# A change to a kernel

A Trainium2 kernel in raw Bass. Each change is traced through the code before it is run; then its result is given, and at the end why.

## The inputs

From the reference program:

~~~python
kernel_name = 'mk_vit_tower_d1_tok_img768_r4_e442e7'
~~~

The reference program's inputs, by name, type and shape:

~~~text
x: float32 [64, 3, 224, 224]
L0_tok_W: float32 [192, 768]
L0_tok_b: float32 [192]
L0_attn_qkv_w: float32 [576, 192]
L0_attn_qkv_b: float32 [576]
L0_attn_ln_g: float32 [192]
L0_attn_ln_b: float32 [192]
L0_ffn_W1: float32 [8, 768, 192]
L0_ffn_b1: float32 [8, 768]
L0_ffn_W2: float32 [8, 192, 768]
L0_ffn_b2: float32 [8, 192]
L0_ffn_Wr1: float32 [192, 192]
L0_ffn_br1: float32 [192]
L0_ffn_Wr2: float32 [8, 192]
L0_ffn_br2: float32 [8]
~~~

## The kernel

This version passes the check below. Parts that the changes do not touch are left out, as marked.

~~~python
from contextlib import ExitStack
import concourse.bass as bass
from concourse import mybir
F32 = mybir.dt.float32
F16 = mybir.dt.float16
BF16 = mybir.dt.bfloat16
U32 = mybir.dt.uint32
ALU = mybir.AluOpType
ACT = mybir.ActivationFunctionType
AX = mybir.AxisListType
P = 128
IMAGES = 64
TOKENS = 196
DIM = 192
HI = DIM - P
PATCH_DIM = 768
PCH = PATCH_DIM // P
HEADS = 12
HEAD_DIM = 16
HG = 4
GROUPS = HEADS // HG
ROWS = 2 * HEAD_DIM
HALF = TOKENS // 2
PAIR = 2
PAIRS = IMAGES // PAIR
COLS = PAIR * TOKENS
TILES = PAIR * 2
STEPS = GROUPS * PAIR
ALL_STEPS = PAIRS * STEPS
BETA = 0.2
# ... lines 31 to 36 stand in the diff
BODIES = PAIRS // BODY_PAIRS
DRAIN = 3
EXPERTS = 8
HIDDEN = 768
FCH = HIDDEN // P
UNITS = FCH // 2
GT = 256
GTILES = GT // P
FGROUPS = IMAGES * TOKENS // GT
EU = EXPERTS * UNITS
LAG = 2
MID = 4
GATE_BLOCKS = 3
STAGES = 4
def wait(eng, sem, value):
    if not isinstance(value, int) or value > 0:
        eng.wait_ge(sem, value)
class Step:
    def __init__(self, body, kk, ahead):
# ... lines 56 to 60 left out
        self.odd = k % 2
        self.group = k % GROUPS
        self.image = (k // GROUPS) % PAIR
        self.first = k % STEPS == 0
        self.before = body + (k // STEPS) // 2
# ... lines 66 to 71 left out
        self.before = body + k // 2
# ... lines 73 to 81 left out
def attention_phase(nc, x_t, w_tok, w_qk_a, w_qk_b, w_v_a, w_v_b, b_tok, b_qk, b_v, ln_cols, row_consts, ident_in,
                    h_dram, att_dram):
    ctx = ExitStack()
    with ctx:
        def sb(name, shape, dt=F32):
            return ctx.enter_context(nc.sbuf_tensor(name, shape, dt))
        def ps(name, shape, dt=F32):
            return ctx.enter_context(nc.psum_tensor(name, shape, dt))
        def sem(name):
            return ctx.enter_context(nc.semaphore(name))
        wtok = sb("wtok", [P, PCH, DIM])
        wtok_h = sb("wtok_h", [P, PCH, DIM], F16)
        wtok_l = sb("wtok_l", [P, PCH, DIM], F16)
        wqk_a = sb("wqk_a", [P, 2 * GROUPS, P])
        wqk_b = sb("wqk_b", [P, 2 * GROUPS, P])
        wv_a = sb("wv_a", [P, DIM])
        wv_b = sb("wv_b", [P, DIM])
        wqk_ah = sb("wqk_ah", [P, 2 * GROUPS, P], BF16)
        wqk_al = sb("wqk_al", [P, 2 * GROUPS, P], BF16)
        wqk_bh = sb("wqk_bh", [P, 2 * GROUPS, P], BF16)
        wqk_bl = sb("wqk_bl", [HI, 2 * GROUPS, P], BF16)
        wv_ah = sb("wv_ah", [P, DIM], BF16)
        wv_al = sb("wv_al", [P, DIM], BF16)
        wv_bh = sb("wv_bh", [P, DIM], BF16)
        wv_bl = sb("wv_bl", [HI, DIM], BF16)
        btok = sb("btok", [HALF, DIM])
        bqk = sb("bqk", [P, 2 * GROUPS])
        bq_scaled = sb("bq_scaled", [P, GROUPS])
        bv = sb("bv", [HALF, DIM])
# ... lines 111 to 118 stand in the diff
        spacer = sb("spacer", [HALF, 1])
        x_buf = [sb(f"x_buf{i}", [P, PCH, COLS]) for i in range(2)]
        x_hi = sb("x_hi", [P, PCH, COLS], F16)
        x_lo = sb("x_lo", [P, PCH, COLS], F16)
        h_buf = sb("h_buf", [HALF, TILES, DIM])
        stats = sb("stats", [HALF, TILES, 6])
        meanvar = sb("meanvar", [HALF, TILES, 2])
        var_eps = [sb(f"var_eps{i}", [HALF, TILES]) for i in range(2)]
        rstd = sb("rstd", [HALF, TILES])
        centred = sb("centred", [HALF, TILES, DIM])
        xn = sb("xn", [HALF, TILES, 2, P])
        xt_a = sb("xt_a", [P, COLS])
        xt_b = sb("xt_b", [P, COLS])
        x_ah = sb("x_ah", [P, COLS], BF16)
        x_al = sb("x_al", [P, COLS], BF16)
        x_b = sb("x_b", [P, COLS], BF16)
        padded = sb("padded", [P, 2 * GROUPS * PAIR, PW])
        beside = sb("beside", [P, 2 * GROUPS * PAIR, TOKENS])
# ... lines 137 to 148 stand in the diff
        att = [sb(f"att{i}", [HALF, TILES, DIM]) for i in range(2)]
        s_bank = [ps(f"s_bank{i}", [P, 2, 256]) for i in range(2)]
        t_bank = [ps(f"t_bank{i}", [P, 2, 256]) for i in range(2)]
        o_bank = ps("o_bank", [P, 512])
# ... lines 153 to 159 stand in the diff
        x_in = [sem(f"x_in{i}") for i in range(2)]
        wtok_split = sem("wtok_split")
        x_hi_ready = sem("x_hi_ready")
        x_lo_ready = [sem(f"x_lo_ready{i}") for i in range(2)]
        p_ready = [sem(f"p_ready{i}") for i in range(2)]
        h_ready = sem("h_ready")
        h_stored = sem("h_stored")
        stats_ready = sem("stats_ready")
        meanvar_ready = sem("meanvar_ready")
        var_ready = sem("var_ready")
        rstd_ready = sem("rstd_ready")
        centred_ready = sem("centred_ready")
        xn_ready = sem("xn_ready")
        xt_a_ready = sem("xt_a_ready")
        xt_b_ready = sem("xt_b_ready")
        x_high = sem("x_high")
        x_split = sem("x_split")
# ... lines 177 to 186 left out
        max_hi_ready = sem("max_hi_ready")
        max_parts_ready = sem("max_parts_ready")
        max_tr_ready = sem("max_tr_ready")
        max_rows_ready = sem("max_rows_ready")
        t_ready = sem("t_ready")
        probs_ready = sem("probs_ready")
        o_ready = sem("o_ready")
        mixed_ready = sem("mixed_ready")
        back_ready = sem("back_ready")
        recip_ready = sem("recip_ready")
        att_ready = sem("att_ready")
        att_stored = [sem(f"att_stored{i}") for i in range(2)]
        LOADS = [(wqk_a, w_qk_a), (wqk_b, w_qk_b), (wv_a, w_v_a), (wv_b, w_v_b), (btok, b_tok),
                 (bqk, b_qk), (bv, b_v), (lnc, ln_cols), (rowc, row_consts), (ident, ident_in)]
        STACKED = 16 * 3 * HG
        USES = 6
        def patch_uses(u):
# ... lines 204 to 210 stand in the diff
            def load_x(pr):
                if pr.there:
                    if not isinstance(pr.u, int) or pr.u >= 2:
                        sp.wait_ge(p_ready[1], patch_uses(pr.u - 2))
                    sp.dma_start(x_buf[pr.q][:], x_t[bass.ds(pr.u, 1)].rearrange("o p c n -> (o p) c n")
                                 ).then_inc(x_in[pr.q], 16)
            def stack(pr, which):
                if pr.there:
                    dst = (q_stack, k_stack)[which][pr.q]
                    tiles = slice(which * GROUPS * PAIR, (which + 1) * GROUPS * PAIR)
                    for part, ready, blocks in ((qk_hi, hi_ready, ((0, 2), (0, 1))[which]),
                                                (qk_lo, lo_ready, ((1,), (2,))[which])):
                        sp.wait_ge(ready, 2 * pr.u + which + 1)
                        for r in blocks:
                            for hh in range(HG):
                                sp.dma_start(dst[32 * r:32 * r + 32, hh::HG, :],
                                             part[32 * hh:32 * hh + 32, tiles, :].rearrange(
                                                 "p (g i) n -> p g (i n)", i=PAIR)
# ... lines 229 to 239 left out
            def step(body, kk):
                k = kk % STEPS
                if kk == -1:
                    sp.dma_start(wtok[:], w_tok).then_inc(wtok_in, 16)
                    load_x(Pair(0, 0, 0))
                    for dst, src in LOADS:
                        sp.dma_start(dst[:], src).then_inc(weights_in, 16)
# ... lines 247 to 265 left out
        def _(pe):
            pe.wait_ge(wtok_split, 2)
            def project_patches(pr, half, c):
                if pr.there:
                    if c == 0:
                        wait(pe, padded_ready, 2 * GROUPS * (pr.u - 1) + 5 + half)
                    tile = 2 * half + c
                    pe.wait_ge(x_lo_ready[half], 2 * pr.u + c + 1)
                    tokens = slice(tile * HALF, (tile + 1) * HALF)
# ... lines 275 to 282 left out
            def claim(pr, n):
                if n < 2:
                    wait(pe, v_ready, PAIR * (pr.u - 1) + n + 1)
                elif n < 4:
                    pe.wait_ge((xt_a_ready, xt_b_ready)[n - 2], pr.u + 1)
                else:
                    pe.wait_ge(padded_ready, 2 * GROUPS * pr.u + n - 3)
                return p_bank[n % 2], p_ready[n % 2]
            def transpose_xn(pr, n):
                if pr.there:
# ... lines 293 to 295 left out
                    for c in range(TILES):
                        last = nc.tensor.transpose(bank[:, c * HALF:(c + 1) * HALF], xn[:, c, n, :],
                                                   ident[0:HALF, 0:HALF])
                    last.then_inc(ready, 1)
            def project_qk(pr, i):
                if pr.there:
# ... lines 302 to 304 left out
                    out = bank[:, 0:COLS]
# ... lines 306 to 310 left out
            def project_v(pr, im, tiles):
                if pr.there and tiles[0] == 0:
                    if isinstance(pr.u, int) and pr.u == PAIRS - 1:
                        pe.wait_ge(padded_ready, 2 * GROUPS * pr.u + 5 + im)
                    else:
                        pe.wait_ge(h_ready, 2 * (pr.u + 1) + im + 1)
                if pr.there:
                    for c in tiles:
                        t0 = (2 * im + c) * HALF
                        tokens = slice(t0, t0 + HALF)
# ... lines 321 to 325 left out
                        last = nc.tensor.matmul(out, x_b[0:HI, tokens], wv_bl[:], start=False, stop=True)
                    if c == 1:
                        last.then_inc(p_ready[im], 1)
            def transpose_back(st):
                if st.there:
                    pe.wait_ge(mixed_ready, st.s + 1)
                    pe.wait_ge(max_rows_ready, min(st.s + 3, ALL_STEPS) if isinstance(st.s, int) else st.s + 3)
                    wait(pe, att_ready, st.s)
                    for u in range(2):
                        last = nc.tensor.transpose(m_bank[0:HALF, u * P:(u + 1) * P],
                                                   mixed[st.odd][:, u * HALF:(u + 1) * HALF], ident[:])
                    last.then_inc(back_ready, 1)
            def head_cols(st, u=None):
                t0 = st.image * TOKENS + (0 if u is None else u * HALF)
                return slice(t0, t0 + (TOKENS if u is None else HALF))
            def scores(st, heads):
                if st.there:
                    if st.first and heads[0] == 0:
                        pe.wait_ge(q_stacked, (st.pair + 1) * STACKED)
                        pe.wait_ge(k_stacked, (st.pair + 1) * STACKED)
                    for hh in heads:
                        head = HG * st.group + hh
# ... lines 348 to 355 stand in the diff
                    if heads[0] == 0:
                        pe.wait_ge(max_rows_ready, st.s + 1)
                    for hh in heads:
                        head = HG * st.group + hh
# ... lines 360 to 370 stand in the diff
                    pe.wait_ge(probs_ready, HG * (st.s + 1))
                    if st.first:
                        pe.wait_ge(v_ready, PAIR * (st.pair + 1))
                    wait(pe, mixed_ready, st.s)
                    for v in range(2):
                        for hh in range(HG):
                            last = nc.tensor.matmul(o_bank[32 * hh:32 * hh + 32, 0:TOKENS],
                                                    v_buf[st.q][:, 2 * st.image + v, HG * st.group + hh, :],
                                                    probs[st.odd][:, hh, v, :], start=(v == 0), stop=(v == 1))
                    last.then_inc(o_ready, 1)
            def transpose_max(st):
                if st.there:
                    pe.wait_ge(max_parts_ready, st.s + 1)
                    wait(pe, att_ready, st.s - 2)
                    for u in range(2):
                        last = nc.tensor.transpose(max_tr[:, u, 0:HALF], max_parts[st.odd][:, u, :],
                                                   ident16[0:HALF, 0:HALF])
                    last.then_inc(max_tr_ready, 1)
# ... lines 389 to 411 left out
                elif k == 4:
                    transpose_xn(Pair(body, kk, 2), 1)
                elif k == 5:
                    project_qk(Pair(body, kk, 2), 2)
            def fill_pipeline():
                first, second = Pair(0, 0, 0), Pair(0, 0, 1)
                for pr in (first, second):
                    for half in range(2):
                        for c in range(2):
                            project_patches(pr, half, c)
                    if pr is first:
                        pe.wait_ge(weights_in, 16 * len(LOADS))
                        pe.wait_ge(consts_set, CONSTS)
                    else:
                        project_v(first, 0, (0, 1))
                        project_v(first, 1, (0, 1))
                    transpose_xn(pr, 0)
# ... lines 429 to 434 stand in the diff
                transpose_back(Step(body, kk, -2))
                scores(Step(body, kk, 1), (0, 1))
                scores_less_max(Step(body, kk, 0), (0, 1))
                mix(Step(body, kk, -1))
                scores(Step(body, kk, 1), (2, 3))
                scores_less_max(Step(body, kk, 0), (2, 3))
                if kk >= 0:
                    before_max(body, kk)
                transpose_max(Step(body, kk, 1))
                if kk >= 0:
                    after_max(body, kk)
            run_bodies(pe, step)
        @block.vector
        def _(dve):
            dve.wait_ge(wtok_in, 16)
            nc.vector.tensor_scalar(wtok_h[:], wtok[:], W_SCALE, None, ALU.mult).then_inc(wtok_split, 1)
            dve.wait_ge(wtok_split, 1)
            nc.vector.scalar_tensor_tensor(wtok_l[:], wtok[:], W_SCALE, wtok_h[:], ALU.mult, ALU.subtract
                                           ).then_inc(wtok_split, 1)
            def split_patches(pr, tile):
                if pr.there:
                    cols = slice(tile * HALF, (tile + 1) * HALF)
                    dve.wait_ge(x_hi_ready, TILES * pr.u + tile + 1)
                    nc.vector.tensor_tensor(x_lo[:, :, cols], x_buf[pr.q][:, :, cols], x_hi[:, :, cols], ALU.subtract
                                            ).then_inc(x_lo_ready[0], 1)
            for tile in range(2):
                split_patches(Pair(0, 0, 0), tile)
            for i in range(2):
                nc.vector.memset(v_buf[i][:], 0.0).then_inc(consts_set, 1)
                nc.vector.memset(max_parts[i][:], 0.0).then_inc(consts_set, 1)
            nc.vector.memset(padded[:], 0.0).then_inc(consts_set, 1)
            nc.vector.memset(minus_half[:], -0.5).then_inc(consts_set, 1)
            nc.vector.memset(one_eps[:], 1.0 + EPS).then_inc(consts_set, 1)
            nc.vector.memset(eps_sq[:], EPS * EPS).then_inc(consts_set, 1)
            dve.wait_ge(consts_set, 8)
# ... lines 470 to 478 stand in the diff
            parts = ((wqk_a, wqk_ah, wqk_al, P), (wqk_b, wqk_bh, wqk_bl, HI), (wv_a, wv_ah, wv_al, P),
                     (wv_b, wv_bh, wv_bl, HI))
            for whole, high, low, n in parts:
                nc.vector.tensor_copy(high[:], whole[:]).then_inc(consts_set, 1)
            dve.wait_ge(consts_set, CONSTS - 4)
            for whole, high, low, n in parts:
                nc.vector.tensor_tensor(low[:], whole[0:n], high[0:n], ALU.subtract).then_inc(consts_set, 1)
            def row_maxima(st, heads):
                if st.there:
                    for hh in heads:
                        dve.wait_ge(s_ready, HG * st.s + hh + 1)
                        nc.vector.reduce_max(row_max[st.odd][:, :, hh:hh + 1], s_bank[hh % 2][0:HALF, :, 0:TOKENS],
                                             AX.X).then_inc(max_ready, 1)
            def split_maxima(st):
# ... lines 493 to 503 stand in the diff
                    wait(dve, att_ready, st.s)
                    if st.first:
                        wait(dve, att_stored[st.q], 16 * st.before)
                    nc.vector.reciprocal(recip[:], back_tr[:, :, :, HEAD_DIM:HEAD_DIM + 1]).then_inc(recip_ready, 1)
                    dve.wait_ge(recip_ready, st.s + 1)
                    width = HG * HEAD_DIM
                    out = att[st.q][:, 2 * st.image:2 * st.image + 2, st.group * width:(st.group + 1) * width]
                    nc.vector.tensor_tensor(out.rearrange("p u (h d) -> p u h d", h=HG),
                                            back_tr[:, :, :, 0:HEAD_DIM],
                                            recip[:].to_broadcast([HALF, 2, HG, HEAD_DIM]), ALU.mult
                                            ).then_inc(att_ready, 1)
            def take_h(pr, half):
                if pr.there:
                    dve.wait_ge(p_ready[half], patch_uses(pr.u))
                    if half == 0:
                        wait(dve, h_stored, 16 * pr.u)
                        wait(dve, xn_ready, pr.u)
                    h2 = h_buf[:, 2 * half:2 * half + 2, :]
                    nc.vector.scalar_tensor_tensor(
                        h2, p_bank[half][0:HALF, 0:2 * DIM].rearrange("p (c e) -> p c e", c=2), 1.0 / W_SCALE,
                        btok[:].unsqueeze(1).to_broadcast([HALF, 2, DIM]), ALU.mult, ALU.add).then_inc(h_ready, 1)
# ... lines 525 to 535 left out
            def take_xt_a(pr):
                if pr.there:
                    dve.wait_ge(p_ready[0], USES * pr.u + 2)
                    wait(dve, x_split, 4 * pr.u)
                    nc.vector.tensor_scalar(xt_a[:], p_bank[0][:, 0:COLS], lnc[:, 0:1], lnc[:, 1:2], ALU.mult, ALU.add
                                            ).then_inc(xt_a_ready, 1)
            def split_low(pr):
                if pr.there:
                    dve.wait_ge(x_high, 2 * (pr.u + 1))
                    nc.vector.tensor_tensor(x_al[:], xt_a[:], x_ah[:], ALU.subtract).then_inc(x_split, 2)
                    nc.vector.tensor_tensor(x_b[HI:P, :], xt_b[HI:P, :], x_b[HI:P, :], ALU.subtract
                                            ).then_inc(x_split, 2)
            def take_v(pr, im):
                if pr.there:
# ... lines 550 to 553 left out
                    nc.vector.tensor_tensor(
                        out, p_bank[im][0:HALF, 0:2 * DIM].rearrange("p (c h d) -> p c h d", c=2, h=HEADS),
                        bv[:].rearrange("p (h d) -> p h d", h=HEADS).unsqueeze(1)
                        .to_broadcast([HALF, 2, HEADS, HEAD_DIM]), ALU.add).then_inc(v_ready, 1)
            def add_tilde(pr, which):
                if pr.there:
                    tiles = slice(which * GROUPS * PAIR, (which + 1) * GROUPS * PAIR)
                    dve.wait_ge(beside_ready, 2 * pr.u + which + 1)
                    wait(dve, lo_ready, 2 * pr.u + which - 1)
                    nc.vector.scalar_tensor_tensor(qk[:, tiles, :], beside[:, tiles, :], rowc[:, 1:2],
                                                   padded[:, tiles, 1:TOKENS + 1], ALU.mult, ALU.add
# ... lines 565 to 614 left out
        def _(act):
            def high_patches(pr, tile):
                if pr.there:
# ... lines 618 to 621 left out
                    cols = slice(tile * HALF, (tile + 1) * HALF)
                    nc.scalar.copy(x_hi[:, :, cols], x_buf[pr.q][:, :, cols]).then_inc(x_hi_ready, 1)
            for tile in range(TILES):
                high_patches(Pair(0, 0, 0), tile)
            act.wait_ge(weights_in, 16 * len(LOADS))
            act.wait_ge(consts_set, CONSTS)
            def exponentials(st, heads):
                if st.there:
                    if heads[0] == 0:
                        wait(act, o_ready, st.s - 1)
                    for hh in heads:
                        act.wait_ge(t_ready, HG * st.s + hh + 1)
                        nc.scalar.activation(probs[st.odd][:, hh], t_bank[hh % 2][0:HALF, :, 0:TOKENS], ACT.Exp
                                             ).then_inc(probs_ready, 1)
            def copy_mixed(st):
                if st.there:
                    act.wait_ge(o_ready, st.s + 1)
                    wait(act, back_ready, st.s - 1)
                    nc.scalar.copy(mixed[st.odd][:], o_bank[:, 0:TOKENS]).then_inc(mixed_ready, 1)
            def copy_max_rows(st):
# ... lines 642 to 648 stand in the diff
                    wait(act, x_split, 4 * pr.u)
                    nc.scalar.activation(xt_b[:], p_bank[1][:, 0:COLS], ACT.Identity, bias=lnc[:, 3:4],
                                         scale=lnc[:, 2:3]).then_inc(xt_b_ready, 1)
            def split_high(pr):
                if pr.there:
                    act.wait_ge(xt_a_ready, pr.u + 1)
                    nc.scalar.copy(x_ah[:], xt_a[:]).then_inc(x_high, 1)
                    act.wait_ge(xt_b_ready, pr.u + 1)
                    nc.scalar.copy(x_b[:], xt_b[:]).then_inc(x_high, 1)
            def take_qk(pr, i):
                if pr.there:
                    which, n = i // GROUPS, 2 + i
                    if i % GROUPS == 0:
                        wait(act, qk_ready, 2 * pr.u + which - 1)
                    act.wait_ge(p_ready[n % 2], USES * pr.u + 2 + n // 2)
                    out = padded[:, PAIR * i:PAIR * (i + 1), 1:TOKENS + 1]
                    src = p_bank[n % 2][:, 0:COLS].rearrange("p (i n) -> p i n", i=PAIR)
                    if which == 0:
                        ins = nc.scalar.activation(out, src, ACT.Identity, bias=bq_scaled[:, i:i + 1],
                                                   scale=rowc[:, 0:1])
# ... lines 669 to 671 left out
            def take_high(pr, which):
                if pr.there:
                    tiles = slice(which * GROUPS * PAIR, (which + 1) * GROUPS * PAIR)
                    wait(act, t_ready, HG * STEPS * (pr.u - 1))
                    act.wait_ge(qk_ready, 2 * pr.u + which + 1)
                    wait(act, (q_stacked, k_stacked)[which], STACKED * pr.u)
                    nc.scalar.copy(qk_hi[:, tiles, :], qk[:, tiles, :]).then_inc(hi_ready, 1)
            def fill_pipeline():
                for u in range(2):
# ... lines 681 to 686 left out
                    for i in range((2 - u) * GROUPS):
# ... lines 688 to 723 left out
        def _(pool):
            def inverse_deviation(pr):
                if pr.there:
                    pool.wait_ge(meanvar_ready, TILES * (pr.u + 1))
                    wait(pool, rstd_ready, pr.u)
                    nc.gpsimd.tensor_tensor(var_eps[0][:], meanvar[:, :, 1], one_eps[:], ALU.mult
# ... lines 730 to 735 left out
            def layernorm(pr):
                if pr.there:
                    pool.wait_ge(h_ready, 2 * (pr.u + 1))
                    nc.gpsimd.tensor_tensor(centred[:], h_buf[:], meanvar[:, :, 0:1].to_broadcast([HALF, TILES, DIM]),
                                            ALU.subtract).then_inc(centred_ready, 1)
# ... lines 741 to 743 left out
                    for n, f0, c0, nf in ((0, 0, 0, P), (1, P, 0, HI), (1, P, HI, HI)):
                        ins = nc.gpsimd.tensor_tensor(xn[:, :, n, c0:c0 + nf], centred[:, :, f0:f0 + nf],
                                                      rstd[:].unsqueeze(2).to_broadcast([HALF, TILES, nf]), ALU.mult)
                    ins.then_inc(xn_ready, 1)
            def split_patches(pr):
                if pr.there:
                    for tile in (2, 3):
                        cols = slice(tile * HALF, (tile + 1) * HALF)
                        pool.wait_ge(x_hi_ready, TILES * pr.u + tile + 1)
                        nc.gpsimd.tensor_tensor(x_lo[:, :, cols], x_buf[pr.q][:, :, cols], x_hi[:, :, cols],
                                                ALU.subtract).then_inc(x_lo_ready[1], 1)
            def add_beside(pr, which):
                if pr.there:
                    tiles = slice(which * GROUPS * PAIR, (which + 1) * GROUPS * PAIR)
                    pool.wait_ge(padded_ready, 2 * GROUPS * pr.u + GROUPS * (which + 1))
                    wait(pool, qk_ready, 2 * pr.u + which - 1)
                    nc.gpsimd.tensor_tensor(beside[:, tiles, :], padded[:, tiles, 0:TOKENS], padded[:, tiles, 2:PW],
                                            ALU.add).then_inc(beside_ready, 1)
            def take_low(pr, which):
                if pr.there:
                    tiles = slice(which * GROUPS * PAIR, (which + 1) * GROUPS * PAIR)
                    wait(pool, t_ready, HG * STEPS * (pr.u - 1))
                    pool.wait_ge(hi_ready, 2 * pr.u + which + 1)
                    wait(pool, (q_stacked, k_stacked)[which], STACKED * pr.u)
                    nc.gpsimd.tensor_tensor(qk_lo[:, tiles, :], qk[:, tiles, :], qk_hi[:, tiles, :], ALU.subtract
                                            ).then_inc(lo_ready, 1)
            def step(body, kk):
                k = kk % STEPS
# ... lines 772 to 777 stand in the diff
                    add_beside(first, 0)
                    add_beside(first, 1)
                    take_low(first, 0)
                    take_low(first, 1)
                    split_patches(Pair(0, 0, 1))
                    inverse_deviation(Pair(0, 0, 1))
                    layernorm(Pair(0, 0, 1))
                elif k == 0:
                    add_beside(Pair(body, kk, 1), 0)
                    add_beside(Pair(body, kk, 1), 1)
                    take_low(Pair(body, kk, 1), 0)
                elif k == 1:
                    split_patches(Pair(body, kk, 2))
                    take_low(Pair(body, kk, 1), 1)
                elif k == 3:
                    inverse_deviation(Pair(body, kk, 2))
                    layernorm(Pair(body, kk, 2))
            run_bodies(pool, step)
def expert_phase(nc, h_dram, att_dram, w1_a, w1_b, w2, b1, wr1_a, wr1_b, br1, wr2_a, wr2_b, br2, b2, expert_ids,
                 ident_in, b1_parts, out):
    ctx = ExitStack()
    with ctx:
        def sb(name, shape, dt=F32):
            return ctx.enter_context(nc.sbuf_tensor(name, shape, dt))
        def ps(name, shape, dt=F32):
            return ctx.enter_context(nc.psum_tensor(name, shape, dt))
        def sem(name):
            return ctx.enter_context(nc.semaphore(name))
# ... lines 806 to 824 left out
        b2_parts = sb("b2_parts", [GATE_BLOCKS * 32, DIM], F16)
# ... lines 826 to 855 left out
        gate_t = sb("gate_t", [GATE_BLOCKS * 32, GT], F16)
# ... lines 857 to 872 left out
        consts_set = sem("consts_set2")
# ... lines 874 to 876 left out
        meanvar_ready = sem("meanvar_ready2")
        var_ready = sem("var_ready2")
# ... lines 879 to 903 left out
        YU = 1 + EXPERTS
        ROUTE_OPS = 12
        CONSTS = 6
        block = ctx.enter_context(nc.Block())
        def run_groups(eng, group):
            for q in range(2):
                group(0, q)
            with eng.Fori(1, FGROUPS // 2) as body:
                for q in range(2):
                    group(body, q)
            group(FGROUPS // 2, 0)
# ... lines 915 to 919 left out
        def _(sp):
# ... lines 921 to 947 left out
            def group(body, q):
# ... lines 949 to 953 left out
            run_groups(sp, group)
# ... lines 955 to 957 left out
        def _(pe):
            pe.wait_ge(small_in, 16 * len(SMALL))
            def transpose_x(body, q):
                g = 2 * body + q
                if in_range(g):
                    pe.wait_ge(xn_ready, g + 1)
                    wait(pe, routed, ROUTE_OPS * (g - 1) + 1)
                    for b in range(2):
                        for j in range(GTILES):
                            last = nc.tensor.transpose(x_bank[:, b, j * P:(j + 1) * P], xn[:, j, b, :], ident[:])
                    last.then_inc(xt_ps_ready, 1)
            def router_hidden(body, q):
                g = 2 * body + q
                if in_range(g):
                    pe.wait_ge(xt_ready, g + 1)
                    wait(pe, gate_t_ready, g)
                    for b, (f0, nf) in enumerate(((0, P), (P, HI))):
                        nc.tensor.matmul(r_bank[0:nf, b, :], r1_a[:, f0:f0 + nf], xt[:, 0, :], start=True, stop=False)
                        last = nc.tensor.matmul(r_bank[0:nf, b, :], r1_b[:, f0:f0 + nf], xt[0:HI, 1, :], start=False,
                                                stop=True)
                    last.then_inc(r1_ready, 1)
            def router_scores(body, q):
                g = 2 * body + q
                if in_range(g):
                    pe.wait_ge(rh_ready, 2 * (g + 1))
                    pe.wait_ge(xh_ready, 3 * (g + 1))
                    for j in range(GTILES):
                        cols = slice(j * P, (j + 1) * P)
                        nc.tensor.matmul(x_bank[:, 0, j * 8:(j + 1) * 8], rh[:, 0, cols], r2_a[:], start=True,
                                         stop=False)
                        last = nc.tensor.matmul(x_bank[:, 0, j * 8:(j + 1) * 8], rh[0:HI, 1, cols], r2_b[:],
                                                start=False, stop=True)
                    last.then_inc(score_ps_ready, 1)
            def transpose_gates(body, q):
                g = 2 * body + q
                if in_range(g):
                    pe.wait_ge(gate_ready, g + 1)
                    for j in range(GTILES):
                        last = nc.tensor.transpose(r_bank[0:GATE_BLOCKS * 32, 0, j * P:(j + 1) * P],
                                                   gate[q][:, j].rearrange("p r e -> p (r e)"), ident[:])
                    last.then_inc(gate_ps_ready, 1)
            def gated_bias(g, q):
# ... lines 1000 to 1002 left out
                for j in range(GTILES):
                    last = nc.tensor.matmul(bank[:, j, 0:DIM], gate_t[:, j * P:(j + 1) * P], b2_parts[:], start=True,
                                            stop=True)
                last.then_inc(y_bias_ready, 1)
            def hidden(g, q, n):
# ... lines 1008 to 1016 left out
                for c in range(2):
                    f = slice((c0 + c) * P, (c0 + c + 1) * P)
# ... lines 1019 to 1023 left out
                    last = nc.tensor.matmul(o, w1l_b[:, e, f], xe[q][:], start=False, stop=True)
                last.then_inc(mid_ready, 1)
            def project(g, q, n):
# ... lines 1027 to 1032 left out
                for j in range(GTILES):
                    cols = slice(j * P, (j + 1) * P)
                    for c in range(2):
# ... lines 1036 to 1038 left out
                        nc.tensor.matmul(o, mh[n % MID][:, c, cols], w2h[:, e, c0 + c, :], start=first, stop=False,
                                         skip_group_check=True)
                        nc.tensor.matmul(o, mh[n % MID][:, c, cols], w2l[:, e, c0 + c, :], start=False, stop=False,
                                         skip_group_check=True)
                        last = nc.tensor.matmul(o, ml[n % MID][:, c, cols], w2h[:, e, c0 + c, :], start=False,
                                                stop=end, skip_group_check=True)
                last.then_inc(mixed_in, 1)
            def group(body, q):
# ... lines 1047 to 1068 left out
            run_groups(pe, group)
        @block.vector
        def _(dve):
# ... lines 1072 to 1076 left out
            b1_split_op(nc.vector.tensor_tensor(b1_rest[0][:], b1_rows[:], b1_split[:, 0], ALU.subtract), 2)
            b1_split_op(nc.vector.tensor_copy(b1_split[:, 1], b1_rest[0][:]), 3)
            b1_split_op(nc.vector.tensor_tensor(b1_rest[1][:], b1_rest[0][:], b1_split[:, 1], ALU.subtract), 4)
            b1_split_op(nc.vector.tensor_copy(b1_split[:, 2], b1_rest[1][:]), 5)
            for i in range(2):
                nc.vector.memset(xe[i][HI:HI + 3, :], 1.0).then_inc(consts_set, 1)
            nc.vector.memset(minus_half[:], -0.5).then_inc(consts_set, 1)
            nc.vector.memset(eps[:], EPS).then_inc(consts_set, 1)
            for i in range(2):
                nc.vector.memset(gate[i][:], 0.0).then_inc(consts_set, 1)
            def split_low(e):
                i = e % STAGES
                dve.wait_ge(w_hi_ready, 3 * (e + 1))
                nc.vector.tensor_tensor(w1l_a[:, e], stage_a[i][:], w1h_a[:, e], ALU.subtract).then_inc(w1_lo_ready, 1)
                nc.vector.tensor_tensor(w1l_b[0:HI, e], stage_b[i][0:HI], w1h_b[0:HI, e], ALU.subtract
# ... lines 1092 to 1103 left out
            def layernorm(body, q):
                g = 2 * body + q
                if in_range(g):
                    dve.wait_ge(rstd_ready, g + 1)
                    wait(dve, xt_ps_ready, g)
                    for j in range(GTILES):
                        for b, f0, c0, nf in ((0, 0, 0, P), (1, P, 0, HI), (1, P, HI, HI)):
                            last = nc.vector.tensor_scalar(xn[:, j, b, c0:c0 + nf], y_buf[q][:, j, f0:f0 + nf],
                                                           meanvar[:, j, 0:1], rstd[:, j:j + 1],
                                                           ALU.subtract, ALU.mult)
                    last.then_inc(xn_ready, 1)
            def split_x(body, q):
                g = 2 * body + q
                if in_range(g):
# ... lines 1118 to 1120 left out
                    nc.vector.tensor_tensor(xl[q][:], xt[:, 0, :], xh[q][:, 0, :], ALU.subtract).then_inc(xl_ready, 1)
                    low = xh[q][HI:P, 1, :]
                    nc.vector.tensor_tensor(low, xt[HI:P, 1, :], low, ALU.subtract).then_inc(xl_ready, 1)
            def route(body, q):
                g = 2 * body + q
                if in_range(g):
# ... lines 1127 to 1135 left out
                    nc.vector.tensor_tensor(less_top[:], score[:], best[:].to_broadcast([P, GTILES, EXPERTS]),
                                            ALU.subtract).then_inc(routed, 1)
# ... lines 1138 to 1149 left out
            def gates(body, q):
                g = 2 * body + q
                if in_range(g):
                    dve.wait_ge(expd_ready, 4 * g + 1)
                    dve.wait_ge(routed, ROUTE_OPS * (g + 1))
                    nc.vector.tensor_tensor(kept[:], expd[:], chosen[:], ALU.mult).then_inc(expd_ready, 1)
# ... lines 1156 to 1161 left out
                    nc.vector.tensor_tensor(gate[q][:, :, :, 0:EXPERTS], kept[:].unsqueeze(2).to_broadcast(shape),
                                            share[:].unsqueeze(2).to_broadcast(shape), ALU.mult
                                            ).then_inc(gate_ready, 1)
            def gates_low(body, q):
                g = 2 * body + q
                if in_range(g):
                    dve.wait_ge(gate_high_ready, g + 1)
                    low = gate_t[64:96, :]
                    nc.vector.tensor_tensor(low, r_bank[64:96, 0, :], low, ALU.subtract).then_inc(gate_t_ready, 1)
# ... lines 1171 to 1176 left out
            def take_expert(g, q, e):
                dve.wait_ge(mixed_in, EU * g + (e + 1) * UNITS)
                dve.wait_ge(ye_taken, YU * g + 1 + e)
                for j in range(GTILES):
                    last = nc.vector.scalar_tensor_tensor(acc[q][:, j, :], y_bank[(q * YU + 1 + e) % 2][:, j, 0:DIM],
                                                          gate[q][:, j, 0, e:e + 1], acc[q][:, j, :], ALU.mult, ALU.add)
                last.then_inc(ye_taken, 1)
            def take_low(g, n):
                dve.wait_ge(mh_ready, EU * g + n + 1)
                wait(dve, mixed_in, EU * g + n - MID + 1)
                nc.vector.scalar_tensor_tensor(ml[n % MID][:], mid_bank[n % MID][:], 0.0, mh[n % MID][:],
                                               ALU.max, ALU.subtract).then_inc(ml_ready, 1)
            def group(body, q):
# ... lines 1190 to 1221 left out
            nc.vector.tensor_tensor(b2_parts[32:64], b2_in[32:64], b2_parts[32:64], ALU.subtract).then_inc(b2_split, 1)
            gates_low(0, 0)
            split_low(1)
            run_groups(dve, group)
        @block.scalar
        def _(act):
            def split_high(e):
                i = e % STAGES
                act.wait_ge(stage_in[i], 48 * (e // STAGES + 1))
                nc.scalar.copy(w1h_a[:, e], stage_a[i][:]).then_inc(w_hi_ready, 1)
                nc.scalar.copy(w1h_b[:, e], stage_b[i][:]).then_inc(w_hi_ready, 1)
                nc.scalar.copy(w2h[:, e], stage_2[i][:]).then_inc(w_hi_ready, 1)
            def take_xt(body, q):
                g = 2 * body + q
                if in_range(g):
# ... lines 1237 to 1239 left out
                    nc.scalar.copy(xt[:], x_bank[:]).then_inc(xt_ready, 1)
                    wait(act, mid_ready, EU * (g - 1))
                    for b in range(2):
                        nc.scalar.copy(xh[q][:, b, :], x_bank[:, b, :]).then_inc(xh_ready, 1)
                    nc.scalar.copy(xe[q][0:HI, :], x_bank[0:HI, 1, :]).then_inc(xh_ready, 1)
# ... lines 1245 to 1257 left out
            def take_gates(body, q):
                g = 2 * body + q
                if in_range(g):
                    act.wait_ge(gate_ps_ready, g + 1)
                    wait(act, y_bias_ready, g)
                    nc.scalar.copy(gate_t[:], r_bank[0:GATE_BLOCKS * 32, 0, :]).then_inc(gate_high_ready, 1)
# ... lines 1264 to 1267 left out
            def group(body, q):
# ... lines 1269 to 1289 left out
            run_groups(act, group)
        @block.gpsimd
        def _(pool):
            pool.wait_ge(consts_set, CONSTS)
# ... lines 1294 to 1310 left out
            def split_low(e):
                pool.wait_ge(w_hi_ready, 3 * (e + 1))
                nc.gpsimd.tensor_tensor(w2l[:, e], stage_2[e % STAGES][:], w2h[:, e], ALU.subtract
                                        ).then_inc(w2_lo_ready, 1)
            def group(body, q):
# ... lines 1316 to 1322 left out
            run_groups(pool, group)
def build(nc, x_t, w_tok, w_qk_a, w_qk_b, w_v_a, w_v_b, b_tok, b_qk, b_v, ln_cols, row_consts, ident, w1_a, w1_b, w2, b1,
# ... lines 1325 to 1328 left out
    attention_phase(nc, x_t, w_tok, w_qk_a, w_qk_b, w_v_a, w_v_b, b_tok, b_qk, b_v, ln_cols, row_consts, ident,
                    h_rows, att_rows)
    def by_group(t):
        return t.rearrange("u c p e -> (u c p) e").rearrange("(g t) e -> g t e", t=GT)
    expert_phase(nc, by_group(h_rows), by_group(att_rows), w1_a, w1_b, w2, b1, wr1_a, wr1_b, br1, wr2_a, wr2_b, br2, b2,
                 expert_ids, ident, b1_parts, out.rearrange("(g t) e -> g t e", t=GT))
def layout(x, L0_tok_W, L0_tok_b, L0_attn_qkv_w, L0_attn_qkv_b, L0_attn_ln_g, L0_attn_ln_b, L0_ffn_W1, L0_ffn_b1,
           L0_ffn_W2, L0_ffn_b2, L0_ffn_Wr1, L0_ffn_br1, L0_ffn_Wr2, L0_ffn_br2):
    import numpy as np
    x = np.asarray(x).reshape(IMAGES, 3, 14, 16, 14, 16).transpose(0, 1, 2, 4, 5, 3)
    x = x.reshape(PAIRS, COLS, PCH, P).transpose(0, 3, 2, 1)
    order = np.arange(2 * DIM).reshape(2 * GROUPS, HG, 1, HEAD_DIM)
    order = np.broadcast_to(order, (2 * GROUPS, HG, 2, HEAD_DIM)).reshape(2 * GROUPS, P)
    qkv_w, qkv_b = np.asarray(L0_attn_qkv_w), np.asarray(L0_attn_qkv_b)
    w_qk = qkv_w[order].transpose(2, 0, 1)
    w_v = qkv_w[2 * DIM:].T
    g, b = np.asarray(L0_attn_ln_g), np.asarray(L0_attn_ln_b)
    ln_cols = np.stack([g[:P], b[:P], np.tile(g[P:], 2), np.tile(b[P:], 2)], axis=1)
    row_consts = np.zeros((P, 2 + HG), np.float32)
    tilde = np.arange(P) % ROWS >= HEAD_DIM
# ... lines 1349 to 1355 stand in the diff
    br1 = np.asarray(L0_ffn_br1)
    return {
        "x_t": x,
        "w_tok": np.asarray(L0_tok_W).T.reshape(PCH, P, DIM).transpose(1, 0, 2),
        "w_qk_a": w_qk[:P], "w_qk_b": np.concatenate([w_qk[P:], w_qk[P:]]),
        "w_v_a": w_v[:P], "w_v_b": np.concatenate([w_v[P:], w_v[P:]]),
        "b_tok": np.tile(np.asarray(L0_tok_b), (HALF, 1)),
        "b_qk": qkv_b[order].T,
        "b_v": np.tile(qkv_b[2 * DIM:], (HALF, 1)),
        "ln_cols": ln_cols, "row_consts": row_consts, "ident": np.eye(P, dtype=np.float32),
        "w1_a": w1[:P], "w1_b": np.concatenate([w1[P:], w1[P:]]), "w2": w2,
        "b1": np.asarray(L0_ffn_b1).reshape(EXPERTS * FCH, P),
        "wr1_a": wr1[:P], "wr1_b": wr1[P:],
        "br1": np.stack([br1[:P], np.tile(br1[P:], 2)], axis=1),
        "wr2_a": wr2[:P], "wr2_b": wr2[P:],
        "br2": np.tile(np.asarray(L0_ffn_br2), (P, GTILES, 1)),
        "b2": np.pad(np.broadcast_to(np.asarray(L0_ffn_b2), (GATE_BLOCKS, EXPERTS, DIM)),
# ... lines 1373 to 1375 left out
def kernel(**inputs):
# ... lines 1377 to 1385 left out
    out = nc.dram_tensor("out_rows", (IMAGES * TOKENS, DIM), F32, kind="ExternalOutput").ap()
    build(nc, out=out, **args)
    result = run_bass_kernel_spmd(nc, [arrays], core_ids=[0])
    return result.results[0]["out_rows"].reshape(IMAGES, TOKENS, DIM)
~~~

## The check

Each version is built for the chip and then run in the instruction-level simulator with its race detector on. The run must end, and the outputs must be finite and agree with the reference within bounds. A version can fail by a data race, a semaphore race, a deadlock, NaN or inf, wrong values, a read of memory that it has not written, or a refusal by the build. The simulator fills memory that was never written with NaN and refuses most reads of bytes that still belong to an earlier tile. The race detector takes semaphore waits and drains, with what follows from them, as order. Queue order serves between TensorE's matmuls and transposes, except in the row-tile case below; on another engine it does not order a compute instruction's write after an earlier compute instruction's read, whatever the distance. It also counts as data races, when nothing orders them, two engines on one PSUM bank and 32-partition quadrant, reads included; two matmuls from different row tiles of one tiling mode into one bank and quadrant; and two Pool instructions in which different Q7 cores both read or both write the same 16 partitions, the cores being counted from each operand's start partition. A wait on an engine's compute instruction covers its earlier compute instructions. Most reads of SBUF or PSUM bytes last written under another tensor's name are refused, padding included.

## Change 1, to the kernel above

~~~diff
--- before.py
+++ after.py
@@ -31,6 +31,9 @@
 EPS = 1e-5
 SCALE = HEAD_DIM ** -0.5
 PW = TOKENS + 2
+PARTS = 3 * ROWS
+STACK = PARTS + 2 * HG
+MAX_SCALE = 64.0
 W_SCALE = 2.0 ** 10
 BODY_PAIRS = 2
 BODY_STEPS = BODY_PAIRS * STEPS
@@ -111,8 +114,7 @@
         lnc = sb("lnc", [P, 4])
         rowc = sb("rowc", [P, 2 + HG])
         ident = sb("ident", [P, P])
-        ident16 = sb("ident16", [P, P], BF16)
-        max_sel = sb("max_sel", [P, HG, HALF], BF16)
+        ident16 = sb("ident16", [P, P], F16)
         minus_half = sb("minus_half", [HALF, TILES])
         one_eps = sb("one_eps", [HALF, TILES])
         eps_sq = sb("eps_sq", [HALF, TILES])
@@ -137,12 +139,11 @@
         qk = sb("qk", [P, 2 * GROUPS * PAIR, TOKENS])
         qk_hi = sb("qk_hi", [P, 2 * GROUPS * PAIR, TOKENS], F16)
         qk_lo = sb("qk_lo", [P, 2 * GROUPS * PAIR, TOKENS], F16)
-        q_stack = [sb(f"q_stack{i}", [3 * ROWS, HEADS, PAIR * TOKENS], F16) for i in range(2)]
-        k_stack = [sb(f"k_stack{i}", [3 * ROWS, HEADS, PAIR * TOKENS], F16) for i in range(2)]
+        q_stack = [sb(f"q_stack{i}", [STACK, HEADS, PAIR * TOKENS], F16) for i in range(2)]
+        k_stack = [sb(f"k_stack{i}", [STACK, HEADS, PAIR * TOKENS], F16) for i in range(2)]
         v_buf = [sb(f"v_buf{i}", [HALF, TILES, HEADS, 32]) for i in range(2)]
         row_max = [sb(f"row_max{i}", [HALF, 2, HG]) for i in range(2)]
-        max_parts = [sb(f"max_parts{i}", [HALF, 2, P], BF16) for i in range(2)]
-        max_rows = [sb(f"max_rows{i}", [P, 2, HALF], BF16) for i in range(2)]
+        max_parts = [sb(f"max_parts{i}", [HALF, 2, P], F16) for i in range(2)]
         probs = [sb(f"probs{i}", [HALF, HG, 2, TOKENS]) for i in range(2)]
         mixed = [sb(f"mixed{i}", [P, TOKENS]) for i in range(2)]
         recip = sb("recip", [HALF, 2, HG, 1])
@@ -153,7 +154,8 @@
         m_bank = ps("m_bank", [P, 512])
         p_bank = [ps(f"p_bank{i}", [P, 512]) for i in range(2)]
         back_tr = m_bank[0:HALF, 0:2 * P].rearrange("p (u h d) -> p u h d", u=2, h=HG)
-        max_tr = m_bank[:, 2 * P:512].bitcast(BF16).rearrange("p (u n) -> p u n", u=2)
+        max_tr = m_bank[:, 2 * P:512].bitcast(F16).rearrange("p (u n) -> p u n", u=2)
+        max_weights_set = sem("max_weights_set")
         wtok_in = sem("wtok_in")
         weights_in = sem("weights_in")
         consts_set = sem("consts_set")
@@ -204,7 +206,7 @@
             return 1 if isinstance(u, int) and u == 0 else USES * u
         def v_uses(u):
             return USES * PAIRS if isinstance(u, int) and u == PAIRS - 1 else USES * u + USES + 1
-        CONSTS = 10 + HG + 2 + 8
+        CONSTS = 10 + 2 + 8
         block = ctx.enter_context(nc.Block())
         @block.sync
         def _(sp):
@@ -348,8 +350,9 @@
                         wait(pe, max_ready, HG * st.s + hh - 1)
                         for u in range(2):
                             last = nc.tensor.matmul(s_bank[hh % 2][0:HALF, u, 0:TOKENS],
-                                                    q_stack[st.q][:, head, head_cols(st, u)],
-                                                    k_stack[st.q][:, head, head_cols(st)], start=True, stop=True)
+                                                    q_stack[st.q][0:PARTS, head, head_cols(st, u)],
+                                                    k_stack[st.q][0:PARTS, head, head_cols(st)],
+                                                    start=True, stop=True)
                         last.then_inc(s_ready, 1)
             def scores_less_max(st, heads):
                 if st.there:
@@ -360,11 +363,8 @@
                         wait(pe, probs_ready, HG * st.s + hh - 1)
                         for v in range(2):
                             out = t_bank[hh % 2][0:HALF, v, 0:TOKENS]
-                            nc.tensor.matmul(out, k_stack[st.q][:, head, head_cols(st, v)],
-                                             q_stack[st.q][:, head, head_cols(st)], start=True, stop=False)
-                            last = nc.tensor.matmul(out, max_sel[:, hh, :],
-                                                    max_rows[st.odd][:].rearrange("p u n -> p (u n)"),
-                                                    start=False, stop=True)
+                            last = nc.tensor.matmul(out, k_stack[st.q][:, head, head_cols(st, v)],
+                                                    q_stack[st.q][:, head, head_cols(st)], start=True, stop=True)
                         last.then_inc(t_ready, 1)
             def mix(st):
                 if st.there:
@@ -429,6 +429,7 @@
                     transpose_xn(pr, 1)
                     for i in range(2 * GROUPS if pr is first else GROUPS):
                         project_qk(pr, i)
+                pe.wait_ge(max_weights_set, 2 * HG)
             def step(body, kk):
                 if kk == -1:
                     fill_pipeline()
@@ -470,9 +471,6 @@
             for i in range(2):
                 nc.vector.memset(v_buf[i][:, :, :, HEAD_DIM:HEAD_DIM + 1], 1.0).then_inc(consts_set, 1)
             dve.wait_ge(weights_in, 16 * len(LOADS))
-            for hh in range(HG):
-                nc.vector.tensor_copy(max_sel[:, hh, :], rowc[:, 2 + hh:3 + hh].to_broadcast([P, HALF])
-                                      ).then_inc(consts_set, 1)
             nc.vector.tensor_scalar(bq_scaled[:], bqk[:, 0:GROUPS], rowc[:, 0:1], None, ALU.mult
                                     ).then_inc(consts_set, 1)
             nc.vector.tensor_copy(ident16[:], ident[:]).then_inc(consts_set, 1)
@@ -493,11 +491,13 @@
                 if st.there:
                     dve.wait_ge(max_ready, HG * (st.s + 1))
                     wait(dve, max_tr_ready, st.s - 1)
-                    parts = max_parts[st.odd][:].rearrange("p u (h r) -> p u h r", h=HG)
-                    nc.vector.tensor_copy(parts[:, :, :, 0], row_max[st.odd][:]).then_inc(max_hi_ready, 1)
+                    parts = max_parts[st.odd][:, :, PARTS:STACK].rearrange("p u (h r) -> p u h r", h=HG)
+                    nc.vector.tensor_scalar(parts[:, :, :, 0], row_max[st.odd][:], 1.0 / MAX_SCALE, None, ALU.mult
+                                            ).then_inc(max_hi_ready, 1)
                     dve.wait_ge(max_hi_ready, st.s + 1)
-                    nc.vector.tensor_tensor(parts[:, :, :, 1], row_max[st.odd][:], parts[:, :, :, 0], ALU.subtract
-                                            ).then_inc(max_parts_ready, 1)
+                    nc.vector.scalar_tensor_tensor(parts[:, :, :, 1], row_max[st.odd][:], 1.0 / MAX_SCALE,
+                                                   parts[:, :, :, 0], ALU.mult, ALU.subtract
+                                                   ).then_inc(max_parts_ready, 1)
             def normalise(st):
                 if st.there:
                     dve.wait_ge(back_ready, st.s + 1)
@@ -642,7 +642,11 @@
                 if st.there:
                     act.wait_ge(max_tr_ready, st.s + 1)
                     wait(act, t_ready, HG * (st.s - 1))
-                    nc.scalar.copy(max_rows[st.odd][:], max_tr[:, :, 0:HALF]).then_inc(max_rows_ready, 1)
+                    heads = slice(HG * st.group, HG * (st.group + 1))
+                    cols = slice(st.image * TOKENS, (st.image + 1) * TOKENS)
+                    out = q_stack[st.q][PARTS:STACK, heads, cols].rearrange("p h (u n) -> p h u n", u=2)
+                    nc.scalar.copy(out, max_tr[PARTS:STACK, :, 0:HALF].unsqueeze(1)
+                                   .to_broadcast([STACK - PARTS, HG, 2, HALF])).then_inc(max_rows_ready, 1)
             def take_xt_b(pr):
                 if pr.there:
                     act.wait_ge(p_ready[1], USES * pr.u + 2)
@@ -772,6 +776,14 @@
                 if kk == -1:
                     first = Pair(0, 0, 0)
                     split_patches(first)
+                    pool.wait_ge(weights_in, 16 * len(LOADS))
+                    pool.wait_ge(x_lo_ready[1], 2)
+                    for i in range(2):
+                        for hh in range(HG):
+                            wait(pool, max_weights_set, i * HG + hh)
+                            nc.gpsimd.tensor_copy(k_stack[i][PARTS:STACK, hh::HG, :],
+                                                  rowc[PARTS:STACK, 2 + hh:3 + hh].unsqueeze(2).to_broadcast(
+                                                      [STACK - PARTS, GROUPS, COLS])).then_inc(max_weights_set, 1)
                     pool.wait_ge(consts_set, CONSTS)
                     inverse_deviation(first)
                     layernorm(first)
@@ -1349,7 +1361,7 @@
     row_consts[:, 0] = np.where(tilde, -BETA * SCALE, (1.0 + BETA) * SCALE)
     row_consts[:, 1] = tilde
     for hh in range(HG):
-        row_consts[ROWS * hh:ROWS * hh + 2, 2 + hh] = -1.0
+        row_consts[PARTS + 2 * hh:PARTS + 2 * hh + 2, 2 + hh] = -MAX_SCALE
     w1 = np.asarray(L0_ffn_W1).transpose(2, 0, 1)
     w2 = np.asarray(L0_ffn_W2).reshape(EXPERTS, DIM, FCH, P).transpose(3, 0, 2, 1)
     wr1, wr2 = np.asarray(L0_ffn_Wr1).T, np.asarray(L0_ffn_Wr2).T
~~~

### Trace

1. The hunks in order.
- Constants: `PARTS` = 96, `STACK` = 104, `MAX_SCALE` = 64.
- `ident16` becomes F16; `max_sel` goes.
- `q_stack`, `k_stack` grow to 104 partitions; `max_parts` becomes F16; `max_rows` goes.
- `max_tr` is bitcast to F16; new semaphore `max_weights_set`.
- `CONSTS` drops from 24 to 20.
- `scores` reads rows `0:PARTS` only.
- `scores_less_max` becomes one matmul over all 104 rows into `t_bank`.
- PE `fill_pipeline` ends with `pe.wait_ge(max_weights_set, 2 * HG)`.
- The four `max_sel` copies on VectorE go, with four `consts_set` increments.
- `split_maxima` writes columns 96:104 of `max_parts`, scaled by 1/64.
- `copy_max_rows` writes `q_stack[st.q][96:104]` from `max_tr[96:104]`.
- Pool writes `k_stack[i][96:104, hh::HG, :]` from `rowc`, eight copies.
- `layout` moves the selectors to rows 96+2hh, value -64.

2. Does `consts_set` still add up? Increments: 2×2 + 4 memsets = 8, two `v_buf` memsets = 10, `bq_scaled` and `ident16` = 12, four high copies = 16, four low parts = 20. `CONSTS` = 20, and `dve.wait_ge(consts_set, CONSTS - 4)` = 16 falls just after the high copies. All increments come from VectorE. The removed copies carried no wait; `dve.wait_ge(weights_in, ...)` stays.

3. Is the arithmetic the same? `parts` is columns 96:104 as `(h r)`, so column 96+2h+r holds part r of head h. The transpose of `max_parts[odd][:, u, :]` ([98,128]) puts that column on partition 96+2h+r. The copy broadcasts these 8 rows to all four heads of the group, query columns `(u n)`. In `k_stack`, head `HG*g+hh` is selected by `hh::HG` and gets `rowc` column 2+hh: -64 on rows 96+2hh and 97+2hh, zero on the other six. The contraction adds -64·(hi+lo) = -max for the head's own maximum, constant over keys. The subtracted value is the same for every key of a query, so `normalise` cancels any rounding in hi+lo. fp16 overflow would need a maximum above 64·65504, while q and k are already F16. -64 is exact in F16. `ident16` and the data are both F16, and the output runs are 98 long, starting at 4-byte boundaries (u·256 elements).

4. Who writes the new bytes before the first read? `max_parts` is zeroed whole by `memset(max_parts[i][:], 0.0)`, so columns 0:96 and 104:128 are defined. `k_stack` rows 96:104: hh = 0..3 covers 12 heads × 392 columns for both i. `q_stack` rows 96:104: step s writes heads `HG*group..`, columns of `st.image`; `scores_less_max(s)` reads `head_cols(st)` of exactly those heads after `pe.wait_ge(max_rows_ready, st.s + 1)`. `scores` runs a step ahead and is cut to `0:PARTS`, so it never touches the unwritten rows. `max_tr[96:104]` lies inside the 128 partitions the transpose writes.

5. Are the operands legal? Every new slice starts at partition 96, a quadrant start, with 8 partitions, input and output alike. The Pool copy has SBUF operands only, shapes [8,3,392] on both sides. The ScalarE copy has three free dims: out strides 392, 98, 1; in strides 0, 256, 1, from PSUM as a read. The `scalar_tensor_tensor` has both SBUF inputs at partition 0. A contraction of 104 rows is within 128. Bytes per partition of the stacks are unchanged, and `max_sel` and `max_rows` are removed, so space shrinks.

6. Do the Pool copies race with each other or with neighbours? `wait(pool, max_weights_set, i * HG + hh)` gives values 0 (skipped), 1, … 7: each copy waits on the one before. Before them, `split_patches(first)` raises `x_lo_ready[1]` to 1, then 2, and `pool.wait_ge(x_lo_ready[1], 2)` covers both; the next increments come later from Pool itself. After the eighth copy no wait on `max_weights_set` stands on Pool; next are `consts_set`, `meanvar_ready` and the `var_eps[0]` product over 98 partitions from partition 0. Counted from the start partition, the copy's 8 partitions (96..103) belong to core 0; the later instructions' partitions 96..97 or 96..111 belong to core 6. Different cores on the same 16 partitions is the pattern the check names. If that rule goes by partition alone, the eighth copy conflicts with an unordered neighbour.

7. Is the eighth copy ordered before that neighbour by another route? PE waits on `max_weights_set` ≥ 8 only at the end of `fill_pipeline`, after `transpose_xn`, which depends on Pool's `layernorm`. `meanvar_ready` derives from `h_ready` and `p_ready`, which follow `x_lo_ready`, not the copies. So no semaphore chain puts copy eight before the `var_eps[0]` instruction. The two share no bytes: the copy reads `rowc` and writes `k_stack[1]`; the neighbour reads `meanvar`, `one_eps` and writes `var_eps[0]`. The Trainium skill, GPSIMD Engine Reference, gives core k partitions 16k..16k+15 and warns that consecutive Pool instructions are no barrier between cores. The check's wording asks only that different cores both read or both write the same 16 partitions, reads included, with no mention of shared bytes. The chained waits and the `x_lo_ready[1]` wait are needed only under that reading, since those instructions share no written bytes either. Copy eight reads and writes block 96..111 as core 0; `var_eps[0]` reads and writes 96..97 as core 6. The pair is unordered on every schedule, unless a wait stands between them.

8. Could such a wait exist? The diff prints `pool.wait_ge(consts_set, CONSTS)` and `inverse_deviation(first)` directly after the loop. Inside, lines 726 to 729 show `pool.wait_ge(meanvar_ready, TILES * (pr.u + 1))` and `wait(pool, rstd_ready, 0)`, which is skipped. The instruction follows at once. `consts_set` is raised by VectorE after `weights_in` only. Lines 525 to 535, which raise `meanvar_ready`, are left out, but the change adds no VectorE wait on `max_weights_set`. The gap stands on the printed lines.

9. Write-after-read on `q_stack` rows 96:104: the region of step s was last read by `scores_less_max(s-12)`; `wait(act, t_ready, HG * (st.s - 1))` covers all steps to s-2. For s = 12 the value is 44, covering steps 0..10. The `stack` DMAs write rows 0:96 only, disjoint from these.

10. PSUM bank `m_bank`: ScalarE now reads only quadrant 3, less than before. `transpose_back(s)` still waits `max_rows_ready` ≥ s+3, and `transpose_max(s)` waits `att_ready` ≥ s-2. `t_bank` keeps `probs_ready`, with one `t_ready` increment per head.

11. Deadlock? The copies need `weights_in`, issued by SP at kk = -1, and Pool's own increments. PE's wait for 8 is met before Pool's `layernorm`, which PE passes earlier. No cycle forms.

12. Weighing. Values, counts, initialisation and space close. The open finding is the eighth `k_stack` copy against the next Pool instruction over 98 partitions: cores 0 and 6 on partitions 96..111 with no wait on `max_weights_set` ≥ 8 on Pool. It rests on the core rule applying across different tensors; if the detector needs shared bytes, the version passes. A build refusal of the broadcast PSUM read ranks lower. The forecast is a data race on Pool in the fill phase.

Verdict before the run: it fails with a data race (chance of passing: 40 in 100).

### Result

The version failed with a data race.

~~~text
RaceCondition: Serialization hazard (Pool instruction with Q7 core 0 reading SBUF partitions 96-111 then Pool instruction with Q7 core 6 reading SBUF partitions 96-111): the earlier instruction is Pool instruction #15 and engine Pool is only synchronized with Pool instructions through #14 when the current instruction issues; two Q7 cores both reading, or both writing, the same 16 SBUF partitions at the same time can corrupt data and hang the Pool engine (seen on trn2 hardware). Make the Pool engine wait for the earlier instruction's completion before it issues the current one.
Earlier instruction:
I-5164 :  PL TensorCopy wait:S[max_weights_set]>=7 out=[dt.float16@k_stack1_set+452760:[[4704, 8], [1568, 3], [1, 392]]] in=[dt.float32@rowc_set+581:[[6, 8], [0, 3], [0, 392]]]  update:S[max_weights_set]++1
Current instruction:
I-5167 :  PL TensorTensor wait:S[meanvar_ready]>=4 out=[dt.float32@var_eps0_set:[[4, 98], [1, 4]]] in=[dt.float32@meanvar_set+1:[[8, 98], [2, 4]], dt.float32@one_eps_set:[[4, 98], [1, 4]]] op=AluOpType.mult  update:S[var_ready]++1
~~~

## Trying a fix

Steps 6 to 8 found this. Pool instruction #15, the eighth `k_stack` copy (I-5164), is core 0 on partitions 96-111; I-5167, writing `var_eps0`, is core 6 there. Pool is synchronized only through #14. A wait for all eight increments after the loop is missing.

~~~diff
--- before.py
+++ after.py
@@ -785,4 +785,5 @@
                                                   rowc[PARTS:STACK, 2 + hh:3 + hh].unsqueeze(2).to_broadcast(
                                                       [STACK - PARTS, GROUPS, COLS])).then_inc(max_weights_set, 1)
+                    pool.wait_ge(max_weights_set, 2 * HG)
                     pool.wait_ge(consts_set, CONSTS)
                     inverse_deviation(first)
~~~

The new wait holds `inverse_deviation(first)` until the eighth copy completes, so every later Pool instruction follows all eight. The increments come from Pool copies already issued, which need only `weights_in`, the two `x_lo_ready[1]` increments and each other, so no deadlock arises. No count or buffer changes. The remaining risk is a fault later in the run, such as the ScalarE broadcast into `q_stack` or the bounds; steps 3, 4 and 9 make that small. Chance of passing: 88 in 100.

The patched version passed the check.

The run confirms that one wait for all eight copies removes the reported pair, and that no second fault was hidden behind it; the patched version was not run on a chip. The patch cures the fault with a real completion order. It gives up only the overlap of the eighth copy with the Pool instructions after it, and every part of the change stays.

## Why change 1 failed

The rule comes from the check and the message: two Q7 cores reading, or both writing, the same 16 partitions conflict, shared bytes or not, and the cores are counted from each operand's start partition. Before the change the `var_eps[0]` product was the same, but every Pool operand shown in this phase started at partition 0, so in the printed lines no other core was on its block. The message reports corruption and hangs seen on trn2; a chip was not run.

The trace in hindsight. One claim is false: step 7 says that the check's reading makes the chained waits needed, but all eight copies start at partition 96 and count as the same core 0, so between the copies no wait is needed under it; the `x_lo_ready[1]` wait is needed. Two smaller claims are false as written. Step 5 says that every new slice starts at partition 96 with 8 partitions, but the new `0:PARTS` slices in `scores` start at partition 0 with 96; they are legal too. Step 8 says that `consts_set` is raised after `weights_in` only, but its first ten increments come before that wait; only the last ten need it. Neither touches the verdict. Steps 6 and 7 decided it, and the message names their pair. The result settles step 12's doubt: the detector needs no shared bytes. The patched version's pass shows that the build accepts the broadcast PSUM read, and bears out the count `CONSTS` = 20 and the -64 arithmetic in the simulator. Step 8 rested on the left-out lines that raise `meanvar_ready`; step 4 rested on the left-out order of ScalarE's steps.

To carry over. When a change adds Pool instructions, count the Q7 cores from each operand's start partition. Where two Pool instructions have different cores both reading, or both writing, the same 16 partitions, check that Pool waits for the earlier one's completion before the later one, even across different tensors. This holds both before the first added instruction and after the last. A chain in which each copy waits on the one before leaves the last copy uncovered.
